# A change to a kernel

A Trainium2 kernel in raw Bass. Each change is traced through the code before it is run; then its result is given, and at the end why.

## The kernel

This version passes the check below. Parts that the changes do not touch are left out, as marked.

~~~python
from contextlib import ExitStack, contextmanager
import numpy as np
import concourse.bass as bass
from concourse import mybir
F32 = mybir.dt.float32
F32R = mybir.dt.float32r
I32 = mybir.dt.int32
U32 = mybir.dt.uint32
BF16 = mybir.dt.bfloat16
U16 = mybir.dt.uint16
U8 = mybir.dt.uint8
ALU = mybir.AluOpType
ACT = mybir.ActivationFunctionType
AX = mybir.AxisListType
ENGINE = mybir.EngineType
N, E, D = 3125, 50000, 256
P = 125
T = N // P
EP = 128
CS = -(-E // EP)
KD = D // 128
# ... lines 22 to 24 left out
RING = 64
LOOPS = CS // RING
S = -(-(CS + T - 1) // QUAD) * QUAD
# ... lines 28 to 31 left out
RUNS = 16
STRIPES = 4
RC = -(-CS // RUNS)
C = RUNS * RC
RUN = RC * EP
EPAD = C * EP
NOWHERE = 8192
BLOCKS = 8
BC = RUN // BLOCKS
PAIR = 2 * P
TH = -(-T // 2)
EH = TH * H
WINDOW = 2 * 128 - H
EDGE_COLS = 512
OWN_COLS = 256
GRP = 5
BODY_TILES = 3
SEAT_BODIES = 19
SEAT_TILES = SEAT_BODIES * BODY_TILES
SEATS = SEAT_TILES * P
UNIT = 5
STRIP = 25
STRIPS = N // STRIP
STRIP_STEPS = 516
STRIP_COLS = (T + 1) * STRIP
STRIP_SLOTS = 16
HOTS = 16
# ... lines 59 to 65 stand in the diff
BIG = 1e30
EPS = 1e-5
IN_PUT, IN_FILL, IN_MAX, IN_EXP, IN_SUM, IN_DIVIDE = 9, 14, 24, 7, 24, 22
# ... lines 69 to 86 left out
    def __init__(self, steps, loads=()):
        self.steps, self.loads, self.out, self.var_ready, self.root_ready = steps, loads, None, None, None
class Steps:
    def __init__(self, eng, sem):
        self.eng, self.sem, self.n, self.i, self.per = eng, sem, 0, None, 0
    def mark(self, ins):
        ins.then_inc(self.sem, 1)
        self.n += 1
        return self.n
    def value(self, n=None):
        n = self.n if n is None else n
        return n if self.i is None else self.i * self.per + n
    def wait(self, n=None):
        self.eng.wait_ge(self.sem, self.value(n))
    def then(self, ins):
        self.mark(ins)
        self.wait()
    @contextmanager
    def loop(self, count, per):
        start = self.n
        with self.eng.Fori(0, count) as i:
            self.i, self.per = i, per
            yield i
            assert self.n - start == per, (self.n - start, per)
        self.i, self.n = None, start + count * per
def at(i, n):
    return bass.ds(i * n, n)
class Stage:
# ... lines 115 to 122 left out
    def sb(self, name, shape, dt=F32):
        return self.ctx.enter_context(self.nc.sbuf_tensor(f"{self.name}_{name}", shape, dt))
    def ps(self, name, shape, dt=F32):
        return self.ctx.enter_context(self.nc.psum_tensor(f"{self.name}_{name}", shape, dt))
    def sem(self, name):
        number = self.g.first_sem + len(self.taken)
        self.taken.append(number)
        return self.ctx.enter_context(self.nc.semaphore(f"{self.name}_{name}", number))
    def sems(self, name, n):
        return [self.sem(f"{name}{i}") for i in range(n)]
    def gathers(self, n, count, first=0):
        numbers = range(first, first + n)
# ... lines 135 to 138 left out
    def dram(self, name, shape, dt=F32):
        return self.nc.dram_tensor(f"{self.name}_{name}", shape, dt, kind="Internal").ap()
# ... lines 141 to 183 left out
    return nc.s_assert_within(value, low, high, skip_runtime_bounds_check_because="the tables are clamped where they are made")
WIDE = 112
def in_two(eng, to, of, sem):
    for rows in (slice(0, WIDE), slice(WIDE, P)):
# ... lines 188 to 196 left out
def spread(ap, p=P):
    n = ap.shape[0]
    return bass.AP(ap.tensor, ap.offset, [[0, p], [1, n]])
def prepare(nc, g, A):
    with Stage(nc, g, "prep") as st:
        PS = S // 4
        thr = st.sb("thr", [T, 1])
        first_i = st.sb("first_i", [1, CS], I32)
        first = st.sb("first", [1, CS])
        ones = st.sb("ones", [T, 128])
# ... lines 207 to 218 left out
        base = st.sb("base", [PS, 4])
# ... lines 220 to 233 left out
        zeros = st.sb("zeros", [EP, C * H])
# ... lines 235 to 239 left out
        pid, window, head, head_f, pid_f, src_i, src_f, high, low_part, high_part, w1, w4 = prep_lookup(nc, g, st, A)
# ... lines 241 to 244 left out
        tabs_out, words_known, made = st.sem("tabs_out"), st.sem("words_known"), st.sem("made")
        spread_first, summed, dv, steps_known = st.sem("spread_first"), st.sem("summed"), st.sem("dv"), st.sem("steps_known")
        node_in, node_set, chunks_known, last_in, zeroed = st.gathers(GRP, T // GRP, 8)[0], st.sem("node_set"), st.sem("chunks_known"), st.sem("last_in"), st.sem("zeroed")
        end_ready, end_turned = st.sem("end_ready"), st.sem("end_turned")
        first_ready, past_ready, rows_ready, turned, wset = st.sem("first_ready"), st.sem("past_ready"), st.sem("rows_ready"), st.sem("turned"), st.sem("wset")
# ... lines 250 to 440 left out
        dv, var_ready, sd_ready = st.sem("dv"), st.sem("var_ready"), st.sem("sd_ready")
# ... lines 442 to 463 left out
                act.wait_ge(var_ready, 1)
                act.activation(sd[:], var[:], ACT.Sqrt, bias=eps[:]).then_inc(sd_ready, 1)
def gin(nc, g, A):
# ... lines 467 to 481 stand in the diff
            with st.block() as block:
                @block.vector
                def _(v):
                    x = g.x[:].rearrange("p t d -> p (t d)")
                    lows = low[:].rearrange("p t d -> p (t d)")
# ... lines 487 to 500 left out
                def _(act):
                    highs = high[:].rearrange("p t d -> p (t d)")
                    with act.Fori(0, T // GRP) as i:
                        for j in range(GRP):
                            act.wait_ge(normed, i * GRP + (j + 1))
                            act.activation(highs[:, at(i * GRP + j, D)], full[:, j, :], ACT.Copy).then_inc(rounded, 1)
                @block.sync
# ... lines 508 to 515 stand in the diff
                z1 = st.sb("z1", [128, F1, N])
                scale = st.sb("scale", [128, F1 + KD])
                shift = st.sb("shift", [128, F1 + KD])
                bias, gamma, beta = (cols[:, layer % 2, n, :] for n in range(3))
# ... lines 520 to 522 left out
class Many:
    def __init__(self, st):
        self.key_of = st.sb("key_of", [128, 128])
        self.node1 = st.sb("node1", [P, T])
        self.rest = st.sb("rest", [128, T, PC], F32R)
        self.keys = st.dram("keys", (P, T))
# ... lines 529 to 578 stand in the diff
    q.then(v.max(s.best[:, 8:16], s.key_left))
    q.mark(v.tensor_copy(s.slots[:, 0:16], s.best[:]))
    q.then(v.tensor_copy(s.slots[:, SLOTS:SLOTS + 16], s.best[:]))
    v.sem_inc(s.slots_ready, 1)
    v.wait_ge(s.slots_out, 1)
    q.mark(v.tensor_copy(many.key_of[:], s.spread[:, 0:128]))
    q.then(v.tensor_scalar(s.node[:], s.turned[:, 0:1], -1.0, 0.0, ALU.add, ALU.max))
    q.then(v.tensor_scalar(s.tile_i[:], s.node[:], 1.0 / P, None, ALU.mult))
    q.then(v.tensor_copy(s.tile_f[:], s.tile_i[:]))
    q.then(v.scalar_tensor_tensor(s.in_tile[:], s.tile_f[:], -float(P), s.node[:], ALU.mult, ALU.add))
# ... lines 589 to 597 stand in the diff
        cols = slice(i * GRP * PC, (i + 1) * GRP * PC)
        v.wait_ge(s.counts_in[i], s.counts_before[i] + 16 * GRP)
        if i != GRP - 1:
            v.wait_ge(rest_ready, i + 1)
        q.then(v.tensor_scalar(s.top, s.counts[:, cols].bitcast(I32), KEEP_TOP, None, ALU.bitwise_and))
        v.tensor_tensor(rest[:, cols], s.counts[:, cols], s.top.bitcast(F32), ALU.subtract).then_inc(rest_ready, 1)
    v.wait_ge(rest_ready, GRP)
    v.sem_inc(rest_ready, 1)
PARTS = ((0, 3), (3, 2))
W = 3 * P
UNITS = T // GRP * len(PARTS)
def nodes(i, h, offset=0):
    t0, n = PARTS[h]
    return bass.ds(i * (GRP * P) + (t0 * P + offset), n * P)
def for_parts_ahead(eng, ahead, behind):
    last = T // GRP - 1
    ahead(0, 0)
    with eng.Fori(0, last) as i:
        ahead(i, 1)
        behind(i, 0)
        ahead(i + 1, 0)
        behind(i, 1)
    ahead(last, 1)
    behind(last, 0)
    behind(last, 1)
def norm_affine(v, q, stat, mv, sd, scale, shift, gamma, beta, var_ready, sd_ready):
# ... lines 624 to 627 left out
    v.tensor_copy(sd[:], mv[:, :, 1]).then_inc(var_ready, 1)
    v.wait_ge(sd_ready, 1)
    q.then(v.reciprocal(scale, sd[:]))
# ... lines 631 to 672 stand in the diff
                def _(pool):
                    many_gathers(pool, s, adj, many)
            @block.vector
            def _(v):
                q = Steps(v, dv)
                q.then(v.memset(eps[:], EPS))
# ... lines 679 to 768 stand in the diff
    with Stage(nc, g, f"gin_down{layer}") as st:
        eps = st.sb("eps", [128, 1])
        stat = st.sb("stat", [128, KD, UNITS * 6])
        mv = st.sb("mv", [128, KD, 2])
        sd = st.sb("sd", [128, KD])
        zp = [[st.ps(f"zp{h}{d}", [128, 512]) for d in range(KD)] for h in range(2)]
        hid_ready, z_done, z_out = (st.sem(n) for n in ("hid_ready", "z_done", "z_out"))
        stats, dv, var_ready, sd_ready, w_in = (st.sem(n) for n in ("stats", "dv", "var_ready", "sd_ready", "w_in"))
        z1f, statf = z1[:].rearrange("p f n -> p (f n)"), stat[:].rearrange("p f c -> p (f c)")
        with st.block() as block:
# ... lines 779 to 784 left out
            def _(act):
                with act.Fori(0, T // GRP) as i:
                    for h in range(len(PARTS)):
                        for f in range(F1):
                            part = z1f[:, nodes(i, h, f * N)]
                            act.activation(part, part, ACT.Relu, scale=scale[:, f:f + 1], bias=shift[:, f:f + 1]).then_inc(hid_ready, 1)
# ... lines 791 to 818 left out
def gin_back(nc, g, last, layer, F1, z2, scale, shift, high, low):
    with Stage(nc, g, f"gin_back{layer}") as st:
        hid = st.sb("hid", [128, 2, KD, W])
        tp = [st.ps(f"tp{j}", [P, 512]) for j in range(GRP)]
        hid_ready, turned, put, rounded = (st.sem(n) for n in ("hid_ready", "turned", "put", "rounded"))
        z2f = z2[:].rearrange("p f n -> p (f n)")
        highs, lows = (a[:].rearrange("p t d -> p (t d)") for a in (high, low))
        with st.block() as block:
            @block.scalar
            def _(act):
                def norm(i, h):
                    t0, n = PARTS[h]
# ... lines 831 to 912 left out
def edge_logits(nc, g, name, el, logit, table, ring, ahead, extra=None):
    UNITS_ALL, AHEAD, LEAD, PICKS, GROUP, LOWS, HIGHS, FETCHES = BLOCKS * RUNS, 6, 4, 8, STRIPES, 8, 5, ahead.plan.in_logits
# ... lines 915 to 919 left out
        rest = st.sb("rest", [P, 2, 2, EH])
        pick = st.sb("pick", [EH, PICKS, BC])
        found = [st.ps(f"found{j}", [EH, 512]) for j in range(AHEAD)]
        joined = [st.ps(f"joined{j}", [128, 512]) for j in range(2)]
        hot_ready, looked_up, picked, added, put, mixed, extra_in = (
            st.sem(n) for n in ("hot_ready", "looked_up", "picked", "added", "put", "mixed", "extra_in"))
        lows_in, highs_in = st.sems("lows_in", LOWS), st.sems("highs_in", HIGHS)
        split, dv = st.sem("split"), st.sem("dv")
        ring.rows_in, ring.before = ring_gathers(st, ahead.plan)
# ... lines 929 to 1029 left out
def segment_scans(nc, g, name, values, op, out_f, out_b, ahead=None, fetches=0):
    inner, outer, empty = (ALU.add, ALU.max, -BIG) if op == "max" else (ALU.mult, ALU.add, 0.0)
    with Stage(nc, g, name) as st:
        gates = st.sb("gates", [128, 2])
        rows = st.sb("rows", [1, 4, 128])
# ... lines 1035 to 1039 left out
        dv, ends, turned, carried, spread_out = (st.sem(n) for n in ("dv", "ends", "turned", "carried", "spread_out"))
        first = st.sb("first", [128, RUN]) if out_b is None else None
# ... lines 1042 to 1100 left out
def edge_weights(nc, g, name, logit, weight, ahead, slope=None, mean=None, top=False):
# ... lines 1102 to 1106 left out
                dv, before_exp, exps = st.sem("dv"), st.sem("before_exp"), st.sem("exps")
# ... lines 1108 to 1146 left out
            turned, put, dv = st.sem("turned"), st.sem("put"), st.sem("dv")
# ... lines 1148 to 1169 left out
def sum_heads(nc, g, name, ring, weight, acc, ahead, edge=None, reload=None):
    WH = weight.shape[2]
    HELD, LAST, PLACES = 3, RUN - LOOPS * EDGE_COLS, RUNS // STRIPES
    PARTS = PLACES * EDGE_COLS // OWN_COLS
# ... lines 1174 to 1180 left out
        rows, loaded = ring.rows, st.sems("loaded", len(ahead.plan.places))
# ... lines 1182 to 1184 left out
        zeros = st.sb("zeros", [P, D + WH])
        part = st.ps("part", [128, SETS, 512])
        numbers = st.ps("numbers", [EP, 512])
        IN_PSUM, scales_in = 512 // WH, st.sem("scales_in")
        scales = st.ps("scales", [EP, 512])[:].rearrange("p (c w) -> p c w", w=WH)
        hot_ready, msg_ready, summed, empty, copied, cleared, back_in = (
            st.sem(n) for n in ("hot_ready", "msg_ready", "summed", "empty", "copied", "cleared", "back_in"))
# ... lines 1192 to 1310 left out
        kept = st.sem("kept")
        (sent,), (before,) = st.gathers(1, T)
# ... lines 1313 to 1376 left out
                def multiply(bank, turned_tiles, weights, ready, taken, done):
                    def stage(i, j):
                        pe.wait_ge(ready, i * GRP + j + 1)
                        pe.wait_ge(taken, i * GRP + max(j - 1, 0))
                        for k in range(KD):
                            mm = pe.matmul(bank[j % 2][:, 0:D], turned_tiles[:, j, k, :], weights[:, k, :], start=(k == 0), stop=(k == KD - 1))
                        mm.then_inc(done, 1)
                    return stage
# ... lines 1385 to 1422 left out
        ahead = Ahead(g, st0, "gat", table, PLAN)
# ... lines 1424 to 1429 left out
        ring = Ring(nc, g, st0, "ring", D + H)
# ... lines 1431 to 1466 left out
        ring = Ring(nc, g, st0, "ring", D + 2 * H)
# ... lines 1468 to 1521 left out
        c_in, dv = st.sem("c_in"), st.sem("dv")
# ... lines 1523 to 1543 left out
        rows, loaded = ring.rows, st.sems("loaded", len(ahead.plan.places))
# ... lines 1545 to 1548 left out
        zeros = st.sb("zeros", [P, D + 1])
        part = st.ps("part", [128, SETS, 512])
        numbers, numbered = st.ps("numbers", [EP, 512]), st.sem("numbered")
        hot_ready, mixed, summed, empty, copied = (st.sem(n) for n in ("hot_ready", "mixed", "summed", "empty", "copied"))
        chunk_of, chunks_in_place = st.sb("chunk_of", [1, S], I32), st.sem("chunks_in_place")
        own_in = st.sems("own_in", RING // 2 // QUAD)
        cleared = st.sem("cleared")
# ... lines 1556 to 1613 left out
        ring = Ring(nc, g, st0, "ring", D + 1)
        ahead = Ahead(g, st0, "edge", table, EDGE_PLAN)
# ... lines 1616 to 1638 left out
        rows = st.sb("rows", [P, T, D])
# ... lines 1640 to 1644 left out
        w_in, made, proj_done, proj_ready, dv, normed, x_turned, x_t_ready, kept, e_done, e_out, out = (
            st.sem(n) for n in ("w_in", "made", "proj_done", "proj_ready", "dv", "normed", "x_turned", "x_t_ready", "kept", "e_done", "e_out", "out"))
        (sent,), (before,) = st.gathers(1, T)
# ... lines 1648 to 1683 left out
                def put(i, j):
                    v.wait_ge(e_done, i * GRP + j + 1 + GRP)
                    v.tensor_copy(ends[:, bass.ds(i * GRP + j, 1), :].rearrange("p t h -> p (t h)"), ep[j % 2][:, 0:2 * H]).then_inc(e_out, 1)
# ... lines 1687 to 1715 left out
                def multiply(i, j):
                    pe.wait_ge(x_t_ready, i * GRP + j + 1)
                    pe.wait_ge(e_out, i * GRP + max(j - 1, 0))
                    for k in range(KD):
                        pe.matmul(ep[j % 2][:, 0:2 * H], x_t[:, j, k, :], proj[:, k, :], start=(k == 0), stop=False)
                    pe.matmul(ep[j % 2][:, 0:2 * H], one_row[:], const[:], start=False, stop=True).then_inc(e_done, 1)
# ... lines 1722 to 1738 left out
        w_in, normed, turned, x_t_ready, done, taken, own_put, alone_put, bent, x_added, dv = (
            st.sem(n) for n in ("w_in", "normed", "turned", "x_t_ready", "done", "taken", "own_put", "alone_put", "bent", "x_added", "dv"))
# ... lines 1741 to 1803 left out
                def multiply(i, j):
                    pe.wait_ge(x_t_ready, i * (2 * GRP) + (2 * j + 2 + 2))
                    pe.wait_ge(taken, i * (2 * GRP) + 2 * max(j - 1, 0))
                    for k in range(KD):
                        pe.matmul(sp_[j % 2][:], x_t[:, j, 0, k, :], w23[:, k, :], start=(k == 0), stop=(k == KD - 1))
                    for k in range(KD):
                        mm = pe.matmul(ap_[j % 2][:, 0:D], x_t[:, j, 1, k, :], w1[:, k, :], start=(k == 0), stop=(k == KD - 1))
                    mm.then_inc(done, 1)
# ... lines 1812 to 1820 left out
        part = st.sb("part", [128, GRP, KD, P])
        tp = [st.ps(f"tp{j}", [128, 512]) for j in range(2)]
        hp = [st.ps(f"hp{j}", [P, 512]) for j in range(2)]
        w_in, normed, turned, part_ready, kept, done, out = (
            st.sem(n) for n in ("w_in", "normed", "turned", "part_ready", "kept", "done", "out"))
# ... lines 1826 to 1841 left out
                def put(i, j):
                    v.wait_ge(done, i * GRP + j + 1 + GRP)
                    v.tensor_tensor(head_out[:, bass.ds(i * GRP + j, 1), :].rearrange("p t h -> p (t h)"), hp[j % 2][:, 0:width], b[:], ALU.add).then_inc(out, 1)
# ... lines 1845 to 1867 left out
                def multiply(i, j):
                    pe.wait_ge(part_ready, i * GRP + j + 1)
                    pe.wait_ge(out, i * GRP + max(j - 1, 0))
                    for k in range(KD):
                        mm = pe.matmul(hp[j % 2][:, 0:width], part[:, j, k, :], w[:, k, :], start=(k == 0), stop=(k == KD - 1))
                    mm.then_inc(done, 1)
# ... lines 1874 to 1884 left out
        hid_done, hid_ready, taken, put, dv = (st.sem(n) for n in ("hid_done", "hid_ready", "taken", "put", "dv"))
# ... lines 1886 to 1969 left out
        turn = st.sb("turn", [128, GRP, KD, P])
        tp = [st.ps(f"tp{j}", [128, 512]) for j in range(3)]
        hp = [st.ps(f"hp{j}", [P, 512]) for j in range(3)]
        w_in, normed, turned, turn_ready, kept, done, out = (
            st.sem(n) for n in ("w_in", "normed", "turned", "turn_ready", "kept", "done", "out"))
# ... lines 1975 to 1995 left out
                def put(i, j):
                    v.wait_ge(done, i * GRP + j + 1 + GRP)
                    v.tensor_tensor(logit[:, bass.ds(i * GRP + j, 1), :].rearrange("p t h -> p (t h)"), hp[j % 3][:, 0:width], b[:, 0, :],
                                    ALU.add).then_inc(out, 1)
# ... lines 2000 to 2019 left out
                def multiply(i, j):
                    pe.wait_ge(turn_ready, i * GRP + j + 1 + 2)
                    pe.wait_ge(out, i * GRP + j + 1)
                    for k in range(KD):
                        mm = pe.matmul(hp[j % 3][:, 0:width], turn[:, j, k, :], w[:, k, :], start=(k == 0), stop=(k == KD - 1))
                    mm.then_inc(done, 1)
# ... lines 2026 to 2036 left out
        dv, waited, gap_ready, exp_ready = (st.sem(n) for n in ("dv", "waited", "gap_ready", "exp_ready"))
# ... lines 2038 to 2634 left out
class Ahead:
    HELD = 8
    def __init__(self, g, st, name, table, plan):
        self.g, self.table, self.plan, self.taken, self.put = g, table, plan, 0, 0
        self.held = st.sb(f"{name}_held", [EP, self.HELD, D])
        counts = [len(self.plan.chunks[k::self.HELD]) for k in range(self.HELD)]
# ... lines 2641 to 2677 left out
    def place_free(self, eng, c, summed, known):
        old, q = c - RING, c // QUAD * QUAD
        eng.wait_ge(summed, eng.value_load(self.g.free_at[0:1, old:old + 1], min_val=1 + HOTS, max_val=old + 1 + T + HOTS))
# ... lines 2681 to 2689 left out
                                            in_offset=bass.IndirectOffsetOnAxis(ap=self.g.src_e[:, c:c + 1], axis=0),
                                            ).then_inc(ring.rows_in[c % RING // QUAD], 16)
def gather_first(pool, g, table, ring, c):
# ... lines 2693 to 2699 stand in the diff
        tile_s = st0.sb("tile_s", [EP, STRIP_STEPS], U16)
        numbers = st0.sb("numbers", [EP, STRIP_COLS], U16)
# ... lines 2702 to 2708 stand in the diff
    with Stage(nc, g, "adj_steps") as st:
        first_i = st.sb("first_i", [1, CS], I32)
        first = st.sb("first", [1, CS])
        thr = st.sb("thr", [STRIPS, 1])
        own = st.sb("own", [STRIPS, 1])
        ones = st.sb("ones", [STRIPS, 128])
# ... lines 2715 to 2722 left out
        base = st.sb("base", [PS, J])
# ... lines 2724 to 2741 left out
        firsts_in, made, first_ready, spread_first, past_ready, summed, end_ready, end_turned = (
            st.sem(n) for n in ("firsts_in", "made", "first_ready", "spread_first", "past_ready", "summed", "end_ready", "end_turned"))
        steps_known, tabs_out, tabs_in, rows_ready, turned, put, dv = (
# ... lines 2745 to 2748 left out
        with st.block() as block:
# ... lines 2750 to 2758 left out
            def _(pool):
                pool.iota(thr[:], pattern=[[0, 1]], base=STRIP, channel_multiplier=STRIP,
                          allow_small_or_imprecise_dtypes=True).then_inc(made, 1)
                pool.iota(own[:], pattern=[[0, 1]], base=0, channel_multiplier=1,
                          allow_small_or_imprecise_dtypes=True).then_inc(made, 1)
                pool.memset(ones[:], 1.0).then_inc(made, 1)
                pool.iota(kio[:], pattern=[[1, CS]], base=0, channel_multiplier=0,
                          allow_small_or_imprecise_dtypes=True).then_inc(made, 1)
                pool.iota(sio[:], pattern=[[1, J]], base=0, channel_multiplier=J,
                          allow_small_or_imprecise_dtypes=True).then_inc(made, 1)
                pool.iota(count[:], pattern=[[1, STRIP_COLS]], base=0, channel_multiplier=0,
                          allow_small_or_imprecise_dtypes=True).then_inc(made, 1)
# ... lines 2771 to 2792 left out
            def _(v):
# ... lines 2794 to 2826 left out
                for j in range(J):
                    v.wait_ge(src_in[j], src_before[j] + 16)
                    v.tensor_copy(src_f[:, j, :], src_rows[:, j, :]).then_inc(rows_ready, 1)
# ... lines 2830 to 2841 left out
                q.then(v.tensor_scalar(inside[:], place[:], 0.0, None, ALU.is_ge))
                q.mark(v.scalar_tensor_tensor(inside[:], place[:], float(STRIP), inside[:], ALU.is_lt, ALU.mult))
                q.then(v.scalar_tensor_tensor(far_s[:], hi_s[:], float(STRIP), place[:], ALU.mult, ALU.add))
                q.then(v.scalar_tensor_tensor(below[:], hi_s[:], -float(T + 1), inside[:], ALU.add, ALU.mult))
# ... lines 2846 to 2863 stand in the diff
            with eng.Fori(0, bodies) as i:
                for j in range(0, BODY, QUAD):
                    quad(i, j)
            for j in range(0, STRIP_STEPS - bodies * BODY, QUAD):
                quad(bodies, j)
        with st.block() as block:
            @block.vector
            def _(v):
                v.memset(none[:], 0.0).then_inc(empty, 1)
                v.memset(zeros[:], 0.0).then_inc(empty, 1)
                v.sem_inc(done, STRIP_SLOTS)
                def quad(i, j):
                    s, k = i * BODY + j, j % STRIP_SLOTS
                    v.wait_ge(done, i * BODY + (j + QUAD))
                    v.tensor_tensor(low[:, k:k + QUAD, :], numbers[:, 0:128].unsqueeze(1).to_broadcast([EP, QUAD, 128]),
                                    lo_s[:, bass.ds(s, QUAD)].unsqueeze(2).to_broadcast([EP, QUAD, 128]), ALU.is_equal).then_inc(hot_ready, 1)
                    v.tensor_tensor(far[:, k:k + QUAD, MAIN:], numbers[:, 0:STRIP].unsqueeze(1).to_broadcast([EP, QUAD, STRIP]),
                                    tile_s[:, bass.ds(s, QUAD)].unsqueeze(2).to_broadcast([EP, QUAD, STRIP]), ALU.is_equal).then_inc(hot_ready, 1)
# ... lines 2882 to 2893 stand in the diff
                    pe.wait_ge(hot_ready, i * (BODY // QUAD * (QUAD + 2)) + (j // QUAD + 1) * (QUAD + 2))
                    pe.wait_ge(cleared, (strips[QUAD - 1] & 127) + 1)
# ... lines 2896 to 2902 stand in the diff
            @block.scalar
# ... lines 2904 to 2924 stand in the diff
                    pool.tensor_tensor(own, own, g.ident[0:P, 0:P], ALU.add).then_inc(mixed, 1)
            @block.sync
            def _(sp):
# ... lines 2928 to 2939 stand in the diff
    sp.dma_start(cols[:, layer % 2, :, :], A["L2_gnn_cols"][layer]).then_inc(w_in, 16)
def row_stats(v, q, tools, rows, mean, rstd, turn):
    n = len(rows)
    q.mark(v.memset(tools.small[:, 5, 0:n], 0.0))
# ... lines 2944 to 2956 left out
    v.wait_ge(tools.root_ready, turn)
# ... lines 2958 to 2962 left out
def build(nc, A, out, layers):
    with ExitStack() as ctx:
# ... lines 2965 to 2970 left out
        g.adj_in = [ctx.enter_context(nc.semaphore(f"adj_in{q}", max(nc.free_semaphores))) for q in range(UNITS_HELD)]
        def sb(name, shape, dt=F32):
            return ctx.enter_context(nc.sbuf_tensor(name, shape, dt))
# ... lines 2974 to 3040 left out
~~~

## The check

Each version is built for the chip and then run in the instruction-level simulator with its race detector on. The run must end, and the outputs must be finite and agree with the reference within bounds. A version can fail by a data race, a semaphore race, a deadlock, NaN or inf, wrong values, a read of memory that it has not written, or a refusal by the build. The simulator fills memory that was never written with NaN and refuses most reads of bytes that still belong to an earlier tile. The race detector takes semaphore waits and drains, with what follows from them, as order. Queue order serves between TensorE's matmuls and transposes, except in the row-tile case below; on another engine it does not order a compute instruction's write after an earlier compute instruction's read, whatever the distance. It also counts as data races, when nothing orders them, two engines on one PSUM bank and 32-partition quadrant, reads included; two matmuls from different row tiles of one tiling mode into one bank and quadrant; and two Pool instructions in which different Q7 cores both read or both write the same 16 partitions, the cores being counted from each operand's start partition. A wait on an engine's compute instruction covers its earlier compute instructions. Most reads of SBUF or PSUM bytes last written under another tensor's name are refused, padding included.

## Change 1, to the kernel above

~~~diff
--- before.py
+++ after.py
@@ -59,7 +59,8 @@
 SETS = 4
 UNITS_HELD = T // UNIT
 PC = P + 1
-ADJ_GROUPS = T + 1
+UP_PARTS = ((0, 4), (4, 4), (8, 4), (12, 4), (16, 3), (19, 3), (22, 3))
+UP_SLOTS = 4
 EXACT = 4096
 SLOTS = 64
 KEEP_TOP = -4096
@@ -467,15 +468,15 @@
     L, EMB = A["L2_gnn_W1"].shape[0], A["L2_gnn_W1"].shape[2]
     F1 = EMB // 128
     with Stage(nc, g, "gin") as st0:
-        adj = st0.dram("adj", (T, 128, ADJ_GROUPS * PC))
+        adj = st0.dram("adj", (T, 128, T * PC))
         w1 = st0.sb("w1", [128, KD, EMB])
         w2 = st0.sb("w2", [128, F1, D])
         cols = st0.sb("cols", [128, 2, 3, F1 + KD])
-        adjacency(nc, g, A, adj)
+        many = Many(st0)
+        adjacency(nc, g, A, adj, many)
         high = st0.sb("high", [P, T, D], F32R)
         low = st0.sb("low", [P, T, D], F32R)
-        ring = st0.sb("ring", [128, UNITS_HELD, 3, UNIT * PC])
-        many = Many(st0)
+        ring = st0.sb("ring", [128, UP_SLOTS, 4, UNIT * PC])
         with Stage(nc, g, "gin_in") as st:
             full = st.sb("full", [P, GRP, D])
             normed, rounded, split, w_in = (st.sem(n) for n in ("normed", "rounded", "split", "w_in"))
@@ -508,8 +509,8 @@
                 def _(sp):
                     load_up(sp, A, 0, w1, w_in)
                     load_cols(sp, A, 0, cols, w_in)
-                    for q in range(UNITS_HELD):
-                        load_adjacency(sp, g, adj, ring, 0, 0, q)
+                    for number in range(UP_SLOTS):
+                        load_adjacency(sp, g, adj, ring, number)
                     sp.wait_ge(w_in, 32)
         for layer in range(L):
             with Stage(nc, g, f"gin_mlp{layer}") as st:
@@ -529,50 +530,36 @@
 def find_many(st, g, adj, many, z1, banks):
     s = Core()
     room = z1[:].rearrange("p f n -> p (f n)")
-    s.degrees = room[0:P, 0:T * P].rearrange("p (t c) -> p t c", c=P)
     s.key_row, s.key_left = room[0:1, N:2 * N], room[0:1, 2 * N:3 * N]
     s.counts = room[:, 2 * N:2 * N + T * PC]
+    small = room[:, 4 * N - 4 * P:]
     s.top = room[:, N - GRP * PC:N].bitcast(I32)
-    s.degree = st.sb("degree", [P, T])
-    s.key = st.sb("key", [P, T])
-    s.ones = st.sb("ones", [1, 128])
+    s.ones = small[0:1, 0:128]
     s.best = st.sb("best", [1, 16])
-    s.slots = st.sb("slots", [1, 128])
+    s.slots = small[0:1, 128:256]
     s.node = st.sb("node", [128, 1])
     s.tile_i = st.sb("tile_i", [128, 1], I32)
     s.tile_f = st.sb("tile_f", [128, 1])
     s.in_tile = st.sb("in_tile", [128, 1])
     s.below = st.sb("below", [128, 1])
-    s.steps = st.sb("steps", [128, T])
-    s.rows_f = st.sb("rows_f", [128, T])
-    s.rows = st.sb("row_list", [128, T], I32)
+    s.steps = small[:, 256:281]
+    s.rows_f = small[:, 281:306]
+    s.rows = small[:, 306:331].bitcast(I32)
     s.spread, s.turned = banks
-    s.made, s.degrees_in, s.key_ready, s.key_out, s.key_in, s.slots_ready, s.slots_out, s.rows_ready = (
-        st.sem(n) for n in ("made", "degrees_in", "key_ready", "key_out", "key_in", "slots_ready", "slots_out", "rows_listed"))
+    s.made, s.key_in, s.slots_ready, s.slots_out, s.rows_ready = (st.sem(n) for n in ("made", "key_in", "slots_ready", "slots_out", "rows_listed"))
     s.counts_in, s.counts_before = st.gathers(GRP, GRP)
     return s
-def many_loads(act, s, adj, many):
-    act.dma_start(s.degrees, adj[:, 0:P, T * PC:T * PC + P].rearrange("t p c -> p t c")).then_inc(s.degrees_in, 16)
-    act.wait_ge(s.key_ready, 1)
-    act.dma_start(many.keys, s.key[:]).then_inc(s.key_out, 16)
-    act.wait_ge(s.key_out, 16)
-    act.dma_start(s.key_row, many.keys.rearrange("(o p) t -> o (p t)", o=1)).then_inc(s.key_in, 16)
 def many_gathers(pool, s, adj, many):
-    pool.iota(many.node1[:], pattern=[[P, T]], base=1, channel_multiplier=1, allow_small_or_imprecise_dtypes=True).then_inc(s.made, 1)
-    pool.iota(s.steps[:], pattern=[[128 * ADJ_GROUPS, T]], base=0, channel_multiplier=0, allow_small_or_imprecise_dtypes=True).then_inc(s.made, 1)
-    pool.memset(s.ones[:], 1.0).then_inc(s.made, 1)
-    pool.memset(s.slots[:], 0.0).then_inc(s.made, 1)
+    pool.iota(s.steps, pattern=[[128 * T, T]], base=0, channel_multiplier=0, allow_small_or_imprecise_dtypes=True).then_inc(s.made, 1)
+    pool.memset(s.ones, 1.0).then_inc(s.made, 1)
+    pool.memset(s.slots, 0.0).then_inc(s.made, 1)
     pool.wait_ge(s.rows_ready, 1)
     rows = adj.rearrange("t p (s c) -> (t p s) c", c=PC)
     for t in (*range(T - GRP, T), *range(T - GRP)):
         pool.indirect_dma_start(out=s.counts[:, t * PC:(t + 1) * PC], out_offset=None, in_=rows,
                                 in_offset=bass.IndirectOffsetOnAxis(ap=s.rows[:, t:t + 1].bitcast(U32), axis=0)).then_inc(s.counts_in[t // GRP], 16)
 def many_slots(v, q, s, many):
-    v.wait_ge(s.made, 4)
-    v.wait_ge(s.degrees_in, 16)
-    by_node = s.degrees.rearrange("p t (n h) -> p h (t n)", h=STRIP)
-    q.then(v.tensor_reduce(s.degree[:], by_node, AX.X, ALU.add))
-    v.scalar_tensor_tensor(s.key[:], s.degree[:], float(EXACT), many.node1[:], ALU.is_ge, ALU.mult).then_inc(s.key_ready, 1)
+    v.wait_ge(s.made, 3)
     v.wait_ge(s.key_in, 16)
     q.then(v.max(s.best[:, 0:8], s.key_row))
     q.then(v.match_replace(s.key_left, s.best[:, 0:8], s.key_row, 0.0))
@@ -589,9 +576,9 @@
     q.then(v.tensor_scalar(s.below[:], s.in_tile[:], 0.0, None, ALU.is_lt))
     q.mark(v.tensor_tensor(s.tile_f[:], s.tile_f[:], s.below[:], ALU.subtract))
     q.then(v.scalar_tensor_tensor(s.in_tile[:], s.below[:], float(P), s.in_tile[:], ALU.mult, ALU.add))
-    q.then(v.scalar_tensor_tensor(s.in_tile[:], s.in_tile[:], float(ADJ_GROUPS), s.tile_f[:], ALU.mult, ALU.add))
-    q.then(v.tensor_scalar(s.rows_f[:], s.steps[:], s.in_tile[:, 0:1], None, ALU.add))
-    v.tensor_copy(s.rows[:], s.rows_f[:]).then_inc(s.rows_ready, 1)
+    q.then(v.scalar_tensor_tensor(s.in_tile[:], s.in_tile[:], float(T), s.tile_f[:], ALU.mult, ALU.add))
+    q.then(v.tensor_scalar(s.rows_f, s.steps, s.in_tile[:, 0:1], None, ALU.add))
+    v.tensor_copy(s.rows, s.rows_f).then_inc(s.rows_ready, 1)
 def many_rests(v, q, s, many, rest_ready):
     rest = many.rest[:].rearrange("p t c -> p (t c)")
     for i in (GRP - 1, *range(GRP - 1)):
@@ -631,42 +618,42 @@
     q.then(v.tensor_tensor(scale, scale, gamma, ALU.mult))
     q.then(v.tensor_tensor(shift, mv[:, :, 0], scale, ALU.mult))
     q.then(v.tensor_tensor(shift, beta, shift, ALU.subtract))
+def parts_ahead(ahead, behind):
+    ahead(0)
+    for p in range(1, len(UP_PARTS)):
+        ahead(p)
+        behind(p - 1)
+    behind(len(UP_PARTS) - 1)
 def gin_up(nc, g, A, layer, L, F1, high, low, many, adj, ring, w1, w2, cols, z1, bias, gamma, beta, scale, shift):
-    BODIES = T // GRP
+    ALL = len(UP_PARTS)
+    UNITS_ALL = ALL * UNITS_HELD
+    first = layer * UNITS_ALL
     with Stage(nc, g, f"gin_up{layer}") as st:
         eps = st.sb("eps", [128, 1])
-        turn = st.sb("turn", [128, 2, KD, W])
-        stat = st.sb("stat", [128, F1, UNITS * 6])
+        turn = st.sb("turn", [128, 2, KD, 4 * P])
+        stat = st.sb("stat", [128, F1, ALL * 6])
         mv = st.sb("mv", [128, F1, 2])
         sd = st.sb("sd", [128, F1])
+        chosen = st.sb("chosen", [P, 2, 128], F32R)
+        rows = st.sb("rows", [128, D], F32R)
         sums = [[st.ps(f"sums{h}{k}", [128, 512]) for k in range(KD)] for h in range(2)]
         zp = [st.ps(f"zp{f}", [128, 512]) for f in range(F1)]
         summed, turn_ready, z_done, z_out = (st.sem(n) for n in ("summed", "turn_ready", "z_done", "z_out"))
         stats, dv, var_ready, sd_ready, used, w_in = (st.sem(n) for n in ("stats", "dv", "var_ready", "sd_ready", "used", "w_in"))
-        chosen = st.sb("chosen", [P, 4, 128], F32R)
-        rows = st.sb("rows", [128, D], F32R)
         chosen_ready, rows_summed, rows_rounded, rows_ready, rest_ready = (
             st.sem(n) for n in ("chosen_ready", "rows_summed", "rows_rounded", "rows_ready", "rest_ready"))
         found = zp[0]
         rest = many.rest[:].rearrange("p t c -> p (t c)")
         s = find_many(st, g, adj, many, z1, (zp[1], zp[2])) if layer == 0 else None
-        z1f, statf = z1[:].rearrange("p f n -> p (f n)"), stat[:].rearrange("p f c -> p (f c)")
         with st.block() as block:
             @block.sync
             def _(sp):
-                def load_part(i, h, number):
-                    for q in range(UNITS_HELD):
-                        sp.wait_ge(used, number + (q + 1))
-                        load_adjacency(sp, g, adj, ring, i, h, q)
                 sp.dma_start(w2[:], A["L2_gnn_W2"][layer].rearrange("(f p) n -> p f n", p=128)).then_inc(w_in, 16)
                 if layer < L - 1:
                     load_cols(sp, A, layer + 1, cols, w_in)
-                with sp.Fori(0, BODIES - 1) as i:
-                    load_part(i, 1, i * (2 * UNITS_HELD))
-                    load_part(i + 1, 0, i * (2 * UNITS_HELD) + UNITS_HELD)
-                load_part(BODIES - 1, 1, (BODIES - 1) * 2 * UNITS_HELD)
-                if layer < L - 1:
-                    load_part(0, 0, (BODIES - 1) * 2 * UNITS_HELD + UNITS_HELD)
+                for u in range(UP_SLOTS, UNITS_ALL + (UP_SLOTS if layer < L - 1 else 0)):
+                    sp.wait_ge(used, u - UP_SLOTS + 1)
+                    load_adjacency(sp, g, adj, ring, first + u)
                 sp.wait_ge(w_in, 32 if layer < L - 1 else 16)
             if layer == 0:
                 @block.gpsimd
@@ -679,90 +666,93 @@
                 if layer == 0:
                     many_slots(v, q, s, many)
                 for t in range(T):
-                    if t >= 4:
-                        v.wait_ge(rows_summed, t - 3)
-                    v.tensor_scalar(chosen[:, t % 4, :], many.key_of[0:P, :], many.node1[:, t:t + 1], None, ALU.is_equal).then_inc(chosen_ready, 1)
+                    if t >= 2:
+                        v.wait_ge(rows_summed, t - 1)
+                    v.tensor_scalar(chosen[:, t % 2, :], many.key_of[0:P, :], many.node1[:, t:t + 1], None, ALU.is_equal).then_inc(chosen_ready, 1)
                 v.wait_ge(rows_rounded, 1)
                 v.tensor_tensor(rows[SLOTS:, :], found[SLOTS:, 0:D], rows[SLOTS:, :].bitcast(F32), ALU.subtract).then_inc(rows_ready, 1)
                 if layer == 0:
                     many_rests(v, q, s, many, rest_ready)
-                def take_stats(i, h):
+                for p, (t0, n) in enumerate(UP_PARTS):
                     for f in range(F1):
-                        v.wait_ge(z_out, (i * 2 + h) * F1 + f + 1 + F1)
-                        v.bn_stats(statf[:, bass.ds(i * 12 + (h * 6 + f * UNITS * 6), 6)], z1f[:, nodes(i, h, f * N)]).then_inc(stats, 1)
-                with v.Fori(0, BODIES) as i:
-                    for h in range(2):
-                        take_stats(i, h)
-                v.wait_ge(stats, UNITS * F1)
+                        v.wait_ge(z_out, p * F1 + f + 1 + F1)
+                        v.bn_stats(stat[:, f, p * 6:(p + 1) * 6], z1[:, f, t0 * P:(t0 + n) * P]).then_inc(stats, 1)
+                v.wait_ge(stats, ALL * F1)
                 norm_affine(v, q, stat, mv, sd, scale[:, 0:F1], shift[:, 0:F1], gamma[:, 0:F1], beta[:, 0:F1], var_ready, sd_ready)
             @block.tensor
             def _(pe):
-                def add_neighbours(i, h):
-                    n = PARTS[h][1]
-                    pe.wait_ge(turn_ready, i * (2 * KD) + (h * KD))
+                def add_neighbours(p):
+                    t0, n = UP_PARTS[p]
+                    h = p % 2
+                    if p >= 1:
+                        pe.wait_ge(turn_ready, p * KD)
                     for q in range(UNITS_HELD):
-                        pe.wait_ge(g.adj_in[q], i * (16 * 2) + 16 * (layer * 2 * BODIES + h + 1))
+                        number = first + p * UNITS_HELD + q
+                        slot = number % UP_SLOTS
+                        pe.wait_ge(g.adj_in[slot], 16 * (number // UP_SLOTS + 1))
                         for c in range(UNIT):
                             t = q * UNIT + c
-                            counts = ring[0:P, q, 0:n, c * PC:(c + 1) * PC].bitcast(F32R)
+                            counts = ring[0:P, slot, 0:n, c * PC:(c + 1) * PC].bitcast(F32R)
                             for k in range(KD):
                                 for piece in (high, low):
                                     mm = pe.matmul(sums[h][k][:, 0:n * PC].rearrange("p (t n) -> p t n", n=PC), piece[:, t, k * 128:(k + 1) * 128],
                                                    counts, start=(t == 0 and piece is high), stop=False)
                         mm.then_inc(used, 1)
-                    if isinstance(i, int) and i == h == 0:
+                        if layer == p == 0 and q == UNITS_HELD - 2:
+                            pe.wait_ge(s.slots_ready, 1)
+                            pe.matmul(s.spread[:, 0:128], s.ones, s.slots, start=True, stop=True)
+                            pe.matmul(s.turned[:, 0:1], s.slots, s.ones[:, 0:1], start=True, stop=True).then_inc(s.slots_out, 1)
+                    if p == 0:
                         choose_rows()
                     if layer == 0:
-                        pe.wait_ge(rest_ready, i + 2)
+                        pe.wait_ge(rest_ready, (t0 + n - 1) // GRP + 2)
                     for k in range(KD):
-                        mm = pe.matmul(sums[h][k][:, 0:n * PC], rows[:, k * 128:(k + 1) * 128],
-                                       rest[:, bass.ds(i * (GRP * PC) + PARTS[h][0] * PC, n * PC)], start=False, stop=True)
+                        mm = pe.matmul(sums[h][k][:, 0:n * PC], rows[:, k * 128:(k + 1) * 128], rest[:, t0 * PC:(t0 + n) * PC], start=False, stop=True)
                     mm.then_inc(summed, 1)
                 def choose_rows():
-                    if layer == 0:
-                        pe.wait_ge(s.slots_ready, 1)
-                        pe.matmul(s.spread[:, 0:128], s.ones[:], s.slots[:], start=True, stop=True)
-                        pe.matmul(s.turned[:, 0:1], s.slots[:], s.ones[:, 0:1], start=True, stop=True).then_inc(s.slots_out, 1)
                     for t in range(T):
                         pe.wait_ge(chosen_ready, t + 1)
                         for piece in (high, low):
-                            mm = pe.matmul(found[:, 0:D], chosen[:, t % 4, :], piece[:, t, :], start=(t == 0 and piece is high),
+                            mm = pe.matmul(found[:, 0:D], chosen[:, t % 2, :], piece[:, t, :], start=(t == 0 and piece is high),
                                            stop=(t == T - 1 and piece is low))
                         mm.then_inc(rows_summed, 1)
                     pe.wait_ge(rows_ready, 1)
-                def multiply(i, h):
-                    n = PARTS[h][1]
-                    pe.wait_ge(turn_ready, i * (2 * KD) + (h * KD + 2 * KD))
+                def multiply(p):
+                    n = UP_PARTS[p][1]
+                    h = p % 2
+                    pe.wait_ge(turn_ready, (p + 2) * KD)
                     for f in range(F1):
-                        pe.wait_ge(z_out, (i * 2 + h) * F1 + f + 1)
+                        pe.wait_ge(z_out, p * F1 + f + 1)
                         for k in range(KD):
                             mm = pe.matmul(zp[f][:, 0:n * P], w1[:, k, f * 128:(f + 1) * 128], turn[:, h, k, 0:n * P],
                                            start=(k == 0), stop=(k == KD - 1))
                         mm.then_inc(z_done, 1)
                 pe.sem_inc(z_done, F1)
-                for_parts_ahead(pe, add_neighbours, multiply)
+                parts_ahead(add_neighbours, multiply)
             @block.scalar
             def _(act):
-                def copy_turned(i, h):
-                    n = PARTS[h][1]
-                    act.wait_ge(summed, i * 2 + (h + 1))
-                    act.wait_ge(z_done, (i * 2 + h) * F1)
+                def copy_turned(p):
+                    n = UP_PARTS[p][1]
+                    h = p % 2
+                    act.wait_ge(summed, p + 1)
+                    if p >= 1:
+                        act.wait_ge(z_done, p * F1)
                     for k in range(KD):
                         act.activation(turn[:, h, k, 0:n * P].rearrange("p (t n) -> p t n", n=P),
                                        sums[h][k][:, 0:n * PC].rearrange("p (t n) -> p t n", n=PC)[:, :, 0:P], ACT.Copy).then_inc(turn_ready, 1)
-                def put(i, h):
-                    n = PARTS[h][1]
+                def put(p):
+                    t0, n = UP_PARTS[p]
                     for f in range(F1):
-                        act.wait_ge(z_done, (i * 2 + h) * F1 + (f + 1 + F1))
-                        act.activation(z1f[:, nodes(i, h, f * N)], zp[f][:, 0:n * P], ACT.Identity,
+                        act.wait_ge(z_done, p * F1 + (f + 1 + F1))
+                        act.activation(z1[:, f, t0 * P:(t0 + n) * P], zp[f][:, 0:n * P], ACT.Identity,
                                        bias=bias[:, f:f + 1]).then_inc(z_out, 1)
                 act.sem_inc(turn_ready, KD)
                 act.sem_inc(z_out, F1)
                 if layer == 0:
-                    many_loads(act, s, adj, many)
+                    act.dma_start(s.key_row, many.keys.rearrange("(o p) t -> o (p t)", o=1)).then_inc(s.key_in, 16)
                 act.wait_ge(rows_summed, T)
                 act.activation(rows[:], found[:, 0:D], ACT.Copy).then_inc(rows_rounded, 1)
-                for_parts_ahead(act, copy_turned, put)
+                parts_ahead(copy_turned, put)
                 act.wait_ge(var_ready, 1)
                 act.activation(sd[:], sd[:], ACT.Sqrt, bias=eps[:]).then_inc(sd_ready, 1)
 def gin_down(nc, g, A, layer, L, F1, z1, w1, w2, bias, gamma, beta, scale, shift):
@@ -2693,7 +2683,7 @@
     pool.indirect_dma_start(out=ring.rows[:, c, 0:D], out_offset=None, in_=table,
                             in_offset=bass.IndirectOffsetOnAxis(ap=g.src_e[:, c:c + 1], axis=0),
                             ).then_inc(ring.rows_in[c // QUAD], 16)
-def adjacency(nc, g, A, adj):
+def adjacency(nc, g, A, adj, many):
     with Stage(nc, g, "adj") as st0:
         lo_s = st0.sb("lo_s", [EP, STRIP_STEPS], U16)
         far_s = st0.sb("far_s", [EP, STRIP_STEPS])
@@ -2702,7 +2692,7 @@
         strip_of = st0.sb("strip_of", [1, STRIP_STEPS], I32)
         end_of = st0.sb("end_of", [1, STRIPS], I32)
         adjacency_steps(nc, g, A, lo_s, far_s, tile_s, numbers, strip_of, end_of)
-        adjacency_counts(nc, g, adj, lo_s, far_s, tile_s, numbers, strip_of, end_of)
+        adjacency_counts(nc, g, adj, many, lo_s, far_s, tile_s, numbers, strip_of, end_of)
 def adjacency_steps(nc, g, A, lo_s, far_s, tile_s, numbers, strip_of, end_of):
     J = 6
     PS = STRIP_STEPS // J
@@ -2846,18 +2836,22 @@
                 q.mark(v.tensor_scalar(tile_s[:], below[:], float(T + 1), None, ALU.add))
                 q.then(v.scalar_tensor_tensor(far_s[:], far_s[:], 1.0, inside[:], ALU.add, ALU.mult))
                 q.then(v.tensor_scalar(far_s[:], far_s[:], -1.0, None, ALU.add))
-def adjacency_counts(nc, g, adj, lo_s, far_s, tile_s, numbers, strip_of, end_of):
+def adjacency_counts(nc, g, adj, many, lo_s, far_s, tile_s, numbers, strip_of, end_of):
     HALF, BODY = STRIP_COLS // 2, 16
     PER_TILE, MAIN = P // STRIP, T * STRIP
+    FROM = 512 - HALF
     with Stage(nc, g, "adj_counts") as st:
         low = st.sb("low", [EP, STRIP_SLOTS, 128], BF16)
         far = st.sb("far", [EP, STRIP_SLOTS, STRIP_COLS], BF16)
         none = st.sb("none", [EP, 128 + 512], BF16)
-        tile = st.sb("tile", [128, 2, ADJ_GROUPS * PC])
-        zeros = st.sb("zeros", [128, STRIP_COLS])
-        part = st.ps("part", [128, SETS, 2, 512])
-        empty, hot_ready, done, copied, cleared, mixed, blank = (
-            st.sem(n) for n in ("empty", "hot_ready", "done", "copied", "cleared", "mixed", "blank"))
+        tile = st.sb("tile", [128, 2, T * PC])
+        zeros = st.sb("zeros", [128, MAIN])
+        part = st.ps("part", [128, SETS, 1024])
+        empty, hot_ready, done, copied, cleared, mixed, blank, numbered, dv, key_ready, key_out, spare_out = (
+            st.sem(n) for n in ("empty", "hot_ready", "done", "copied", "cleared", "mixed", "blank", "numbered", "dv", "key_ready", "key_out", "spare_out"))
+        spare = st.sb("spare", [128, SETS, STRIP])
+        degree = st.sb("degree", [P, T])
+        key = st.sb("key", [P, T])
         put = st.sems("put", 2)
         def for_steps(eng, quad):
             bodies = STRIP_STEPS // BODY
@@ -2882,12 +2876,17 @@
                     for n in range(QUAD):
                         v.tensor_scalar(far[:, k + n, 0:MAIN], numbers[:, 0:MAIN], far_s[:, bass.ds(s + n, 1)], None, ALU.is_equal).then_inc(hot_ready, 1)
                 for_steps(v, quad)
+                q = Steps(v, dv)
+                v.wait_ge(spare_out, 1)
+                v.wait_ge(numbered, 1)
+                q.then(v.tensor_reduce(degree[:], spare[0:P, :, :].rearrange("p s h -> p h s"), AX.X, ALU.add))
+                v.scalar_tensor_tensor(key[:], degree[:], float(EXACT), many.node1[:], ALU.is_ge, ALU.mult).then_inc(key_ready, 1)
             @block.tensor
             def _(pe):
                 pe.wait_ge(empty, 1)
                 for n in range(SETS):
                     for b in range(2):
-                        mm = pe.matmul(part[:, n, b, :], none[:, 0:128], none[:, 128:], start=True, stop=True)
+                        mm = pe.matmul(part[:, n, b * 512:(b + 1) * 512], none[:, 0:128], none[:, 128:], start=True, stop=True)
                 mm.then_inc(cleared, SETS)
                 def quad(i, j):
                     strips = load_steps(nc, ENGINE.PE, strip_of, i * BODY + j, QUAD, STRIPS - 1)
@@ -2896,7 +2895,7 @@
                     for n, strip in enumerate(strips):
                         kept, k = strip & (SETS - 1), (j + n) % STRIP_SLOTS
                         for b in range(2):
-                            mm = pe.matmul(part[:, bass.ds(kept, 1), b, 0:HALF].rearrange("p a c -> p (a c)"), low[:, k, :],
+                            mm = pe.matmul(part[:, bass.ds(kept, 1), FROM + b * HALF:FROM + (b + 1) * HALF].rearrange("p a c -> p (a c)"), low[:, k, :],
                                            far[:, k, b * HALF:(b + 1) * HALF], start=False, stop=True, skip_group_check=True)
                         mm.then_inc(done, 1)
                 for_steps(pe, quad)
@@ -2904,21 +2903,23 @@
             def _(act):
                 act.wait_ge(empty, 2)
                 act.wait_ge(blank, 1)
-                nothing = zeros[:].rearrange("p (b c) -> p b c", b=2)
                 for w in range(STRIPS):
                     t, n = w // PER_TILE, w % PER_TILE
                     last = act.value_load(end_of[0:1, w:w + 1], min_val=1, max_val=STRIP_STEPS + STRIP_SLOTS) if w < STRIPS - 1 else STRIP_STEPS + STRIP_SLOTS
                     if n == 0 and t >= 2:
                         act.wait_ge(put[t % 2], 16 * (t // 2))
                     act.wait_ge(done, last)
-                    held = part[:, w % SETS, :, 0:HALF]
-                    to = tile[:, t % 2, :].rearrange("p (b a c) -> p b a c", b=2, c=PC)[:, :, :, n * STRIP:(n + 1) * STRIP]
-                    act.activation(to, held.rearrange("p b (a c) -> p b a c", c=STRIP), ACT.Copy).then_inc(copied, 1)
+                    held = part[:, w % SETS, FROM:FROM + MAIN]
+                    to = tile[:, t % 2, :].rearrange("p (a c) -> p a c", c=PC)[:, :, n * STRIP:(n + 1) * STRIP]
+                    act.activation(to, held.rearrange("p (a c) -> p a c", c=STRIP), ACT.Copy).then_inc(copied, 1)
                     act.wait_ge(copied, w + 1)
-                    act.activation(held, nothing, ACT.Copy).then_inc(cleared, 1)
+                    act.activation(held, zeros[:], ACT.Copy).then_inc(cleared, 1)
+                act.wait_ge(cleared, STRIPS + SETS)
+                act.activation(spare[:], part[:, :, FROM + MAIN:FROM + STRIP_COLS], ACT.Copy).then_inc(spare_out, 1)
             @block.gpsimd
             def _(pool):
                 pool.memset(tile[:], 0.0).then_inc(blank, 1)
+                pool.iota(many.node1[:], pattern=[[P, T]], base=1, channel_multiplier=1, allow_small_or_imprecise_dtypes=True).then_inc(numbered, 1)
                 for t in range(T):
                     pool.wait_ge(copied, PER_TILE * (t + 1))
                     own = tile[0:P, t % 2, t * PC:t * PC + P]
@@ -2928,12 +2929,16 @@
                 for t in range(T):
                     sp.wait_ge(mixed, t + 1)
                     sp.dma_start(adj[t, :, :], tile[:, t % 2, :]).then_inc(put[t % 2], 16)
+                sp.wait_ge(key_ready, 1)
+                sp.dma_start(many.keys, key[:]).then_inc(key_out, 16)
+                sp.wait_ge(key_out, 16)
                 for n in range(2):
                     sp.wait_ge(put[n], 16 * len(range(n, T, 2)))
-def load_adjacency(sp, g, adj, ring, i, h, q):
-    t0, n = PARTS[h]
-    tiles = adj.rearrange("t p c -> p t c")[:, bass.ds(i * GRP + t0, n), q * (UNIT * PC):(q + 1) * (UNIT * PC)]
-    sp.dma_start(ring[:, q, 0:n, :], tiles).then_inc(g.adj_in[q], 16)
+def load_adjacency(sp, g, adj, ring, number):
+    part, q = divmod(number % (len(UP_PARTS) * UNITS_HELD), UNITS_HELD)
+    t0, n = UP_PARTS[part]
+    tiles = adj.rearrange("t p c -> p t c")[:, t0:t0 + n, q * (UNIT * PC):(q + 1) * (UNIT * PC)]
+    sp.dma_start(ring[:, number % UP_SLOTS, 0:n, :], tiles).then_inc(g.adj_in[number % UP_SLOTS], 16)
 def load_up(sp, A, layer, w1, w_in):
     sp.dma_start(w1[:], A["L2_gnn_W1"][layer].rearrange("(k p) n -> p k n", p=128)).then_inc(w_in, 16)
 def load_cols(sp, A, layer, cols, w_in):
~~~

### Trace

1. Hunks in order.
- Constants: `ADJ_GROUPS` goes; `UP_PARTS` (7 parts), `UP_SLOTS = 4`.
- `gin`: `adj` has T*PC columns, `Many` is allocated before `adjacency`, `ring` is [128, 4, 4, 630], four preloads.
- `find_many`: `ones`, `slots`, `steps`, `rows_f`, `rows` become views of `z1`; degree loads go; `made` counts 3; row pitch T.
- `gin_up`: unrolled over parts; `chosen` has 2 slots; `ring` slot is `number % 4`; the slots matmuls move.
- `adjacency_counts`: `part` is [128, 4, 1024] with `FROM`; `spare` is new; `degree`, `key`, the `node1` iota and the `keys` store move here.
- `load_adjacency` takes a running number.

2. PSUM layout. STRIP_COLS = 650, HALF = 325, MAIN = 625, FROM = 187. Half 0 writes columns 187..511 and half 1 writes 512..836, so each matmul stays in one bank. Four sets of two banks make 8. `held` is 187..811, the spare columns 812..836. ScalarE now reads and writes `held` across two banks in one instruction; the Trainium skill, "Advanced Engine Details and Errata", allows multi-bank reads on trn2. Shapes: `to` is [128, 25, 25], matching `held`; `zeros` is 625 wide.

3. Can the uncleared spare columns lose their sums? The opening `start=True` matmuls each write a full bank, so every written-bit is set. Later matmuls use `start=False`, and ScalarE writes leave the bits alone. Set s therefore accumulates the degree parts of strips with w % 4 = s. Column h (25 values) is selected by `tile_s`; the old code summed over all strips into `degree` [P, T] by the same h, with STRIP = T = 25. The new reduce sums 4 sets of `spare` [128, 4, 25] viewed "p h s": the same total. Steps outside a strip carry `tile_s` = T+1 = 26, matching no column in 0..24.

4. Is the spare read ordered? ScalarE waited `done >= STRIP_STEPS + STRIP_SLOTS` = 532 at w = 124, covering all matmuls. `cleared` ends at 4 + 125 = 129 = STRIPS + SETS, which the new wait asks for. VectorE waits `spare_out` and `numbered`, reduces under `q.then`, raises `key_ready`; SP stores `keys` and waits `key_out` 16. The Pool iota writes `node1`, another tensor than the neighbouring memset of `tile`. `key_row` is read in a later block; this rests on block ends, like `adj` itself.

5. Do the views of `z1` collide? `small` starts at 4N - 500 = 12000, which needs F1 >= 4; F1 comes from a shape not printed, and 4 + F1 banks cap it at 4. With F1 = 4, `small` is f = 3, nodes 2625..3124; used columns 0..330 are nodes 2625..2955, tiles 21 to 23. Tile 21 belongs to part 5, tiles 22, 23 to part 6. `counts` spans 6250..9399, `top` 2495..3124, `key_row` 3125..6249: none reaches 12000. All views are written under the name of `z1` before being read: Pool writes `steps`, `ones`, `slots` (made = 3, waited on by VectorE).

6. When does `put` overwrite those views? `put(p)` follows `multiply(p)`, which TensorE issues after `add_neighbours(p+1)`. The wait there is `rest_ready >= (t0+n-1)//5 + 2`: for parts 0..6 the last tiles are 3, 7, 11, 15, 18, 21, 24, giving 2, 3, 4, 5, 5, 6, 6. `many_rests` runs groups 4, 0, 1, 2, 3, so group g is ready at g+2 and group 4 at 1; the extra increment gives 6. Each part's groups are covered.
- `put(0)`, f = 2, writes 6250..6749: counts of group 0 (6250..6879), consumed at 2; known 3.
- `put(1)` writes up to 7249, group 1 (to 7509), consumed at 3; known 4.
- `put(2)` up to 7749, group 2, consumed at 4; known 5.
- `put(3)` up to 8249, group 3 (8140..8769), consumed at 5; part 4 waited 5.
- `put(4)`, f = 0, writes 2000..2374, below `top`; `put(5)` writes 2375..2749 after 6, when `top` is finished.
- `put(0)`, f = 3, writes 9375..9874, touching group 4's counts, consumed at 1.
- `put(5)` and `put(6)` overwrite `small`: all gathers completed before `rest_ready` reached 6, via `counts_in`.

7. Ring counts. 35 units per layer. Unit `number` sits in slot number % 4 and is that slot's (number // 4 + 1)-th load, matching the wait. SP loads u = 4 after `used >= 1`, u = 34 after 31, and u = 35..38 after 32..35, the final value of `used`. Layer 1 has first = 35: unit 35 is slot 3, wait 16*9 = 144; slot 3 got 3, 7, ..., 35, nine loads. A slot is reloaded only after its reader, which waited for the previous load, so one DMA per semaphore is in flight. `number % 35` gives part 0, q = 0..3 for the next layer. `adj_in` has 5 semaphores, 4 used.

8. Are widths legal? n = 4 gives 4*126 = 504 and 500 columns, within 512; `bn_stats` reads 500 elements, up from 375, and its limit the Trainium skill does not say. The float32r matmul output has an even inner size of 126 as before.

9. `turn`, `sums`, `zp`. `turn_ready` starts at 2; `copy_turned(p)` brings it to 2(p+2). `add_neighbours(p)` reuses `sums[h]` of p-2, needing 2p = `p * KD`. `multiply(p)` waits (p+2)*KD. `copy_turned(p)` overwrites `turn[h]` read by `multiply(p-2)`, finished at 4 + 4(p-1) = p*F1. `multiply(p)` waits `z_out >= 4p+f+1`, which is `put(p-1)` at f. Orders: TensorE a0, a1, m0, a2; ScalarE c0, c1, p0, c2. c2 needs `summed` 3 and m0; a2 needs c0; m1 needs c1 and p0: no cycle.

10. `found` bank. ScalarE copies after `rows_summed >= 25`, VectorE reads after `rows_rounded`, TensorE waits `rows_ready` before `multiply(0)` writes `zp[0]`. `chosen` slot t % 2 waits `rows_summed >= t-1`, the reader of t-2. The slots matmuls now come after q = 3; VectorE needs only `made` and `key_in` to raise `slots_ready`. Its reads of `zp[1]`, `zp[2]` end before `chosen_ready` is raised by later instructions, so `multiply(0)` follows them.

11. Row indices: t*128*25 + in_tile*25 + tile_f matches "(t p s)" with s = 25; the maximum, under 80000, is exact in fp32.

12. Space in `gin_up`, bytes per partition. `ring` 37800 to 40320 (+2520); `turn` 6000 to 8000 (+2000); `chosen` 2048 to 1024 (-1024); `stat` 960 to 672 (-288); removed small tiles 200 + 1024 + 300 (-1524). Net about +1684. In `adjacency`, `many` adds about 13.2 KB while `high`, `low`, `ring` are not yet allocated. The moves into `z1` suggest a tight budget, but the global allocations are left out and the total cannot be formed. Semaphores rise by 5 in `adj_counts`; the supply is also left out.

13. Weighing. No printed line leaves an access unordered, and all counts are reachable. The riskiest new access is `put(3)` over group 3's counts, closed by `pe.wait_ge(rest_ready, (t0 + n - 1) // GRP + 2)` for part 4. The residual risk is a build refusal for space or the two-bank operand. The forecast is a pass.

Verdict before the run: it passes the check (chance of passing: 66 in 100).

### Result

The version passed the check. It also gave the right result on a Trainium2 chip.

## Why change 1 passed

A near version failed with a data race:

~~~text
PsumBankConflict: PSUM bank conflict (core 0): DVE READ(adj_counts_part) and the earlier Activation READ(adj_counts_part) both use PSUM bank 1, partitions 0-31, and nothing orders them: the earlier instruction is Activation instruction #1208 and engine DVE is only synchronized with Activation instructions through #1201.
Prior Instruction I-43811 : ACT Activation wait:S[adj_counts_done]>=532 out=[dt.float32@adj_counts_tile_set+100:[[6300, 128], [126, 25], [1, 25]]] in=[dt.float32@adj_counts_part_set+187:[[4096, 128], [1, 625]], 0, 1, 0] func=ActivationFunctionType.Copy  update:S[adj_counts_copied]++1
[cut]
~~~

From that version to this one:

~~~diff
--- before.py
+++ after.py
@@ -2848,6 +2848,7 @@
         zeros = st.sb("zeros", [128, MAIN])
         part = st.ps("part", [128, SETS, 1024])
-        empty, hot_ready, done, copied, cleared, mixed, blank, numbered, dv, key_ready, key_out = (
-            st.sem(n) for n in ("empty", "hot_ready", "done", "copied", "cleared", "mixed", "blank", "numbered", "dv", "key_ready", "key_out"))
+        empty, hot_ready, done, copied, cleared, mixed, blank, numbered, dv, key_ready, key_out, spare_out = (
+            st.sem(n) for n in ("empty", "hot_ready", "done", "copied", "cleared", "mixed", "blank", "numbered", "dv", "key_ready", "key_out", "spare_out"))
+        spare = st.sb("spare", [128, SETS, STRIP])
         degree = st.sb("degree", [P, T])
         key = st.sb("key", [P, T])
@@ -2877,7 +2878,7 @@
                 for_steps(v, quad)
                 q = Steps(v, dv)
-                v.wait_ge(done, STRIP_STEPS + STRIP_SLOTS)
+                v.wait_ge(spare_out, 1)
                 v.wait_ge(numbered, 1)
-                q.then(v.tensor_reduce(degree[:], part[0:P, :, FROM + MAIN:FROM + STRIP_COLS].rearrange("p s h -> p h s"), AX.X, ALU.add))
+                q.then(v.tensor_reduce(degree[:], spare[0:P, :, :].rearrange("p s h -> p h s"), AX.X, ALU.add))
                 v.scalar_tensor_tensor(key[:], degree[:], float(EXACT), many.node1[:], ALU.is_ge, ALU.mult).then_inc(key_ready, 1)
             @block.tensor
@@ -2914,4 +2915,6 @@
                     act.wait_ge(copied, w + 1)
                     act.activation(held, zeros[:], ACT.Copy).then_inc(cleared, 1)
+                act.wait_ge(cleared, STRIPS + SETS)
+                act.activation(spare[:], part[:, :, FROM + MAIN:FROM + STRIP_COLS], ACT.Copy).then_inc(spare_out, 1)
             @block.gpsimd
             def _(pool):
~~~

The most exposed place was the degree read at the end of `adjacency_counts`. With `FROM` = 187, `held` covers columns 187..811 of a set and the spare columns cover 812..836, so the end of `held` (512..811) and all the spare columns lie in the set's second bank (columns 512..1023).

In the near version VectorE reduced straight from `part` after `v.wait_ge(done, STRIP_STEPS + STRIP_SLOTS)`, which orders it behind TensorE and, through TensorE's own waits on `cleared`, behind earlier ScalarE instructions (the message says through #1201), but not behind ScalarE's copy of the last strip (#1208). ScalarE's copy of the last strip waits on the same count, 532, so both can start together. The message names this pair: an Activation copy with `wait:S[adj_counts_done]>=532` reading 625 columns from `+187`, against a DVE read in bank 1. Strip 124 uses set 0, banks 0 and 1.

The deciding rule comes from the check and agrees with the Trainium skill, "PSUM — Partial Sum Buffer": two engines on one bank and quadrant collide even when both read and the columns are disjoint, with an error status and wrong data. No chip run of the near version is shown here.

The passing version keeps VectorE out of `part`. ScalarE waits `act.wait_ge(cleared, STRIPS + SETS)`, 129, which is its own last clear, and copies the spare columns into `spare` in SBUF. VectorE reads `spare` after `v.wait_ge(spare_out, 1)`.

The trace in hindsight. Step 4 decided it, following `cleared` = 129 and `spare_out` to the reduce, though it did not name the collision between `held` and the spare columns in one bank. No step's numbers are false. Step 2 is wrong to say that ScalarE "now" works across two banks in one instruction: the old `held = part[:, w % SETS, :, 0:HALF]` already took 325 columns from each of two banks, so only the contiguous span across the bank boundary is new, and the two-bank risk in step 13 was smaller than stated. Step 5 took F1 = 4 from an unprinted shape, step 4 assumed that block ends order `keys`, and step 3's reading of `tile_s` leans on left-out lines. The result settles the open doubts of steps 8, 12 and 13: the 500-element `bn_stats`, the space, the semaphore supply and the operand that runs across the bank boundary all built, and the chip run gave the right result.

To carry over. When a change adds a VectorE or ScalarE read of PSUM columns in a bank that the other engine also reads or clears, check that its waits cover that engine's last access, directly or through TensorE's own waits; the matmul count alone need not cover it, and disjoint columns in one bank and quadrant do not separate them.
